# A change to a kernel

A Trainium2 kernel in raw Bass. Each change is traced through the code before it is run; then its result is given, and at the end why.

## The inputs

From the reference program:

~~~python
kernel_name = 'mk_hybrid_d1_jaxref_r8_379b2b'
~~~

The reference program's inputs, by name, type and shape:

~~~text
L0_attn_a_x: float32 [4, 512, 128]
L0_attn_a_Wq: float32 [128, 128]
L0_attn_a_Wk: float32 [128, 128]
L0_attn_a_Wv: float32 [128, 128]
L0_attn_a_Wo: float32 [128, 128]
L0_attn_a_bo: float32 [128]
L0_attn_b_A: float32 [256, 16]
L0_attn_b_Bm: float32 [256, 16]
L0_attn_b_Cm: float32 [16, 256]
L0_attn_b_Dv: float32 [256]
L0_attn_b_W_dt: float32 [256, 1]
L0_attn_b_conv_w: float32 [256, 1, 3]
L0_attn_b_W_in: float32 [512, 128]
L0_attn_b_W_out: float32 [128, 256]
L0_ffn_Wg: float32 [8, 128]
L0_ffn_bg: float32 [8]
L0_ffn_bias: float32 [8]
L0_ffn_W1: float32 [8, 512, 128]
L0_ffn_b1: float32 [8, 512]
L0_ffn_W2: float32 [8, 128, 512]
L0_ffn_b2: float32 [8, 128]
L0_ffn_Ws1: float32 [512, 128]
L0_ffn_bs1: float32 [512]
L0_ffn_Ws2: float32 [128, 512]
L0_ffn_bs2: float32 [128]
~~~

## The kernel

This version passes the check below. Parts that the changes do not touch are left out, as marked.

~~~python
from contextlib import ExitStack
import numpy as np
import concourse.bass as bass
from concourse import mybir
ALU = mybir.AluOpType
ACT = mybir.ActivationFunctionType
AX = mybir.AxisListType
F32 = mybir.dt.float32
F16 = mybir.dt.float16
I32 = mybir.dt.int32
BF16 = mybir.dt.bfloat16
P = 128
D = 128
B = 4
L = 512
# ... lines 16 to 19 left out
MAX_AT = 6 * HD
E = 8
X = E + 1
F = 512
C = F // P
# ... lines 25 to 30 left out
FFNS = 2
# ... lines 32 to 57 left out
def ring_order():
    order = [("xn", 0), ("qk", 0), ("v", 0), ("kT", 0, 0), ("qT", 0, 0), ("kT", 0, 1), ("qT", 0, 1)]
    order += [("S", 0, u) for u in range(3)]
    for n in range(PAIRS):
        a, p = divmod(n, HP)
        after = n + 1 < PAIRS
        if after:
            order += [("S", n + 1, 0), ("S", n + 1, 1)]
        order += [("T", n, 0)]
        if after:
            order += [("S", n + 1, 2)]
        order += [("T", n, 1)]
        if n >= 2 and n % 2 == 0:
            order += [("w", n // 2 - 1)]
        order += [("T", n, 2)]
        if a >= 1 and p == 1:
            order += [("at", a - 1)]
        if a >= 1 and p == 2:
            order += [("wo", a - 1)]
        if a + 1 < B:
            order += {0: [("xn", a + 1)], 1: [("qk", a + 1), ("v", a + 1)],
                      5: [("kT", a + 1, 0), ("qT", a + 1, 0)], 6: [("kT", a + 1, 1), ("qT", a + 1, 1)]}.get(p, [])
    return order + [("w", QUADS - 1), ("at", B - 1), ("wo", B - 1)]
TURN = {unit: i for i, unit in enumerate(ring_order())}
# ... lines 82 to 88 stand in the diff
LAG = 3
WT = 8
WROW = 2 * F
GROUPS = (0, 4, 13, 26, NT)
EXPERTS = (0, 13, 26, NT)
IN_RANGE = "a tile's expert is a count of at most E, its rows lie below E + 1 lists"
BIAS_ROWS = 3 * E * C
S_AT = TILES_OF
ROW_AT = S_AT + NT
BASE_AT = ROW_AT + NT
ONES_AT = BASE_AT + E
MOD_AT = ONES_AT + E
# ... lines 101 to 108 stand in the diff
    order = []
    def of_shared(r, b):
        return [("su", r, b, c) for c in range(C)]
    def of_tiles(r):
        for k in range(NT + LAG):
            if k < NT:
                yield ("tr", r, k)
            if 1 <= k <= NT:
                yield ("up", r, k - 1)
            if k >= LAG:
                yield ("dn", r, k - LAG)
    def of_choice(b):
        return [("gr", 0, b), ("rt", 0, b)]
    order += [("gx", 0, 0), ("gx", 0, 1), ("gg", 0, 0), ("gx", 0, 2), ("gg", 0, 1), ("gg", 0, 2)] + of_choice(0)
    order += of_shared(0, 0) + of_choice(1) + [("gx", 0, 3), ("gg", 0, 3)] + of_choice(2) + of_shared(0, 1) + of_choice(3)
    for b in range(B):
        order += [("sd", 0, b)]
        if b + 2 < B:
            order += of_shared(0, b + 2)
        order += [("ba", 0, b)]
    order += [("wa",), ("sw",)]
# ... lines 130 to 134 left out
    order += [("sx", 0), ("dt", 0)] + of_scan("xc", 0) + of_scan("y", 0) + [("sx", 1)] + of_scan("xc", 1) + [("dt", 1), ("sx", 2)]
    order += [("mo", 0)] + of_scan("y", 1) + [("sx", 3), ("gx", 1, 0), ("dt", 2), ("gg", 1, 0)] + of_scan("y", 2)
    order += half_shared(0, 0) + [("mo", 1), ("gr", 1, 0)] + half_shared(0, 1) + [("rt", 1, 0)] + of_scan("xc", 2)
    order += [("gx", 1, 1), ("sd", 1, 0), ("dt", 3), ("gg", 1, 1)] + half_shared(1, 0) + [("mo", 2)] + of_scan("y", 3)
    order += [("gr", 1, 1)] + half_shared(1, 1) + [("ba", 1, 0)] + of_scan("xc", 3) + [("gx", 1, 2), ("rt", 1, 1), ("sd", 1, 1)]
    order += [("gg", 1, 2)] + half_shared(2, 0) + [("mo", 3), ("gr", 1, 2)] + half_shared(2, 1) + [("ba", 1, 1), ("gx", 1, 3)]
    order += [("rt", 1, 2), ("gg", 1, 3)] + half_shared(3, 0) + [("sd", 1, 2), ("gr", 1, 3)] + half_shared(3, 1)
    order += [("ba", 1, 2), ("rt", 1, 3), ("sd", 1, 3), ("ba", 1, 3)]
# ... lines 143 to 145 left out
def ring_of(unit):
    if unit[0] == "y":
        return "y"
    if unit[0] == "xc" or unit[0] == "su" and unit[1] == 1:
        return "wide"
    if unit[0] in ("sx", "dt", "mo") or unit[0] in ("gx", "gg", "gr", "rt", "sd", "ba") and unit[1] == 1:
        return "rest"
    return "all"
def homes():
    homes, in_ring, in_bank = {}, {ring: 0 for ring in RINGS}, [0] * BANKS
    for unit in bank_order():
        ring = ring_of(unit)
        bank = RINGS[ring][in_ring[ring] % len(RINGS[ring])]
        in_ring[ring] += 1
        in_bank[bank] += 1
        homes[unit] = (bank, in_bank[bank])
    return homes
HOMES = homes()
def bank_of(unit):
    return HOMES[unit][0]
def count_of(unit):
# ... lines 167 to 173 stand in the diff
            return ctx.enter_context(nc.sbuf_tensor(name, shape, dt))
        def sem(name):
            return ctx.enter_context(nc.semaphore(name))
        ps = ctx.enter_context(nc.psum_tensor("ps", [P, 8, 512], F32))
        wqkv = sb("wqkv", [P, 3 * D])
        wo = sb("wo", [P, D])
        bo = sb("bo", [P, D])
        w1 = sb("w1", [P, 2, X, F], F16)
        b1 = sb("b1", [P, X * C])
        w2 = sb("w2", [P, 2, X, C, D], F16)
        b2 = sb("b2", [X, D])
        wg = sb("wg", [P, E])
        gate_rows = sb("gate_rows", [2, TT, E])
        a_mat = sb("a_mat", [P, 2, N])
        bm = sb("bm", [P, 2, N])
        cm = sb("cm", [N, ED])
        wdt = sb("wdt", [P, 2])
        conv = sb("conv", [P, 2, K])
        cos = sb("cos", [P, TT, 2, HD])
        sin = sb("sin", [P, TT, 2, HD])
        ident = sb("ident", [P, P])
        ident16 = sb("ident16", [P, P], BF16)
        neg_eye = sb("neg_eye", [P, 2, P], BF16)
        mask_qk = sb("mask_qk", [P, 2, P], BF16)
        mask_kq = sb("mask_kq", [P, 2, P], BF16)
        ones = sb("ones", [2, P])
        minus_half = sb("minus_half", [P, TT])
        step_inner = sb("step_inner", [P, 2, STEP_AT + N])
        step_w = sb("step_w", [P, STEP_AT + N])
        wa = sb("wa", [N, 1])
        x_all = sb("x_all", [P, B, TT, D])
        bias_rows = sb("bias_rows", [P, P], BF16)
# ... lines 206 to 212 stand in the diff
        sq_sum = sb("sq_sum", [P, TT])
        mean = sb("mean", [P, NORMS, TT])
        spacer = sb("spacer", [P, 1])
        var_eps = sb("var_eps", [P, NORMS, TT])
        rstd = sb("rstd", [P, NORMS, TT])
        shift = sb("shift", [P, NORMS, TT])
        xn = sb("xn", [P, TT, D])
        xnT = sb("xnT", [P, L])
        qk_sb = sb("qk_sb", [P, TT, 2 * D])
        xout = qk_sb[:, 0:2, :].rearrange("p a (b d) -> p (a b) d", d=D)
        rope_c = sb("rope_c", [P, TT, 2 * D])
        rope_s = sb("rope_s", [P, TT, 2 * D])
        q_tok = sb("q_tok", [P, 2, TT, H, W2], BF16)
        k_tok = sb("k_tok", [P, TT, H, W2], BF16)
        row_maxima = sb("row_maxima", [P, TT, H])
        max_rest = sb("max_rest", [P, TT, 2])
        v_flat = sb("v_tok", [P, 2 * TT * HP * VS + VW])
        v_tok = v_flat[:, 0:2 * TT * HP * VS].rearrange("p (a t g w) -> p a t g w", a=2, t=TT, g=HP)
        fold = sb("fold", [P, Q * VW])
        heads_arena = sb("heads_arena", [P, 8192])
# ... lines 233 to 250 left out
        idx = sb("idx", [P, FFNS, B, TT, 2], I32)
        of_row = sb("of_row", [P, TT, 2, E])
        wts_raw = sb("wts_raw", [P, TT, 2])
        wts = sb("wts", [P, FFNS, B, TT, 2])
# ... lines 255 to 257 left out
        goes_to = sb("goes_to", [P, YT], I32)
        arena = sb("arena", [P, 2 * X * F])
        w1_raw = arena[:, 0:X * F].rearrange("p (e f) -> p e f", e=X)
        w2_raw = arena[:, X * F:2 * X * F].rearrange("p (e c d) -> p e c d", e=X, c=C)
# ... lines 262 to 272 left out
        def part(t, at, shape, dt=F32):
            size = int(np.prod(shape)) * (1 if dt == F32 else 2) // (1 if dt == F32 else 4)
# ... lines 275 to 278 left out
        tile_row, weight_row, tile_expert = (weighed[:, NT * i:NT * (i + 1)].bitcast(I32) for i in range(4, 7))
# ... lines 280 to 284 left out
        xrow4 = part(probs_words, 0, [B, TT, ROW], F16)
        xrow4_words = probs_words[:, 0:B * TT * ROW // 2].rearrange("p (a t w) -> p a t w", a=B, t=TT)
# ... lines 287 to 289 left out
        xrow = part(probs_words, 3584, [2, TT, ROW], F16)
        xrow_words = probs_words[:, 3584:3584 + TT * ROW].rearrange("p (a t w) -> p a t w", a=2, t=TT)
# ... lines 292 to 324 left out
        xg = part(qk_words, 0, [XG, ROW], F16)
        xg_words = qk_words[:, 0:XG * ROW // 2].rearrange("p (a w) -> p a w", a=XG)
        over = part(v_words, 1536, [E, TILES_OF])
        past = part(v_words, 1536 + E * TILES_OF, [NT, E])
        rows_dram = [nc.dram_tensor(f"rows_dram{r}", [ROWS, ROW // 2], I32, kind="Internal") for r in range(FFNS)]
        weights_dram = nc.dram_tensor("weights_dram", [X * P, WROW], F16, kind="Internal")
        y_dram = nc.dram_tensor("y_dram", [RESULTS, D], F32, kind="Internal")
# ... lines 332 to 360 left out
        bias_added = sem("bias_added")
        bank_full = [sem(f"bank_full{i}") for i in range(BANKS)]
        bank_free = [sem(f"bank_free{i}") for i in range(BANKS)]
        late_in = sem("late_in")
        goes_to_ready = sem("goes_to_ready")
        scale_rows_ready = sem("scale_rows_ready")
        zeroed = sem("zeroed")
        weights_stored = sem("weights_stored")
        wt_loaded = [sem(f"wt_loaded{i}") for i in range(WT)]
        post_step = sem("post_step")
        xf_ready = sem("xf_ready")
        rows_ready = sem("rows_ready")
        x16_ready = sem("x16_ready")
        sel_ready = sem("sel_ready")
        route_ready = sem("route_ready")
        idx_ready = sem("idx_ready")
        scattered = [sem(f"scattered{b}") for b in range(B)]
        map_ready = sem("map_ready")
        bias_ready = sem("bias_ready")
        own_high_ready = sem("own_high_ready")
        own_low_ready = sem("own_low_ready")
# ... lines 382 to 387 stand in the diff
        combined = sem("combined")
        xsf_ready = sem("xsf_ready")
        residual_ready = sem("residual_ready")
        wb_ready = sem("wb_ready")
        step_ready = sem("step_ready")
        state_ready = sem("state_ready")
        centre_ready = sem("centre_ready")
        diff_ready = sem("diff_ready")
        gate_ready = sem("gate_ready")
        shift_ready = sem("shift_ready")
        win_dv_ready = sem("win_dv_ready")
        far_step = sem("far_step")
        far_combined = sem("far_combined")
        xnT_ready = sem("xnT_ready")
        out_stored = sem("out_stored")
        x_dram = x_in.rearrange("b (t p) d -> b p t d", p=P)
        out_dram = out.rearrange("b (t p) d -> b p t d", p=P)
# ... lines 405 to 411 stand in the diff
            return xf4[:, b] if r == 0 else xf[:, b % 2]
        def x16T_of(r, b):
            return x16T4[:, b] if r == 0 else x16T[:, b % 2]
        def z_of(b):
            return z_odd if b % 2 else z_even
        def hid16_of(b):
            return hid16_odd if b % 2 else hid16_even
        def routeT_of(r, b):
            return routeT4[:, b] if r == 0 else routeT
        def xrow_of(r, b):
            return xrow4[:, b] if r == 0 else xrow[:, b % 2]
        def xrow_words_of(r, b):
            return xrow4_words[:, b] if r == 0 else xrow_words[:, b % 2]
        block = ctx.enter_context(nc.Block())
        def whole(t):
            return t[:] if not isinstance(t, bass.AP) else t
        def whole_row(t):
            return t.rearrange("p e f -> p (e f)" if len(t.shape) == 3 else "p e c d -> p (e c d)")
        def piece_of(t, piece):
            return whole_row(t)[:, piece * PIECE:(piece + 1) * PIECE]
        PV_BANK = 6
        Q2_BANK = 7
        def slot_of(unit):
            return TURN[unit] % RING
        def bank(unit, k=0):
            return 2 * slot_of(unit) + k
        def filled(unit):
            return TURN[unit] // RING + 1
        def half_bank(n):
            return ps[:, Q2_BANK, (n % 2) * (L // 2):(n % 2 + 1) * (L // 2)].bitcast(BF16)
        @block.sync
        def _(sp):
            sp.dma_start(x_all[:, 0], x_dram[0]).then_inc(x_loaded[0], 16)
            sp.dma_start(ident[:], ident_dram).then_inc(ident_in, 16)
            for dst, src in attn_loads:
                sp.dma_start(whole(dst), src).then_inc(consts_in, 16)
            sp.dma_start(x_all[:, 1], x_dram[1]).then_inc(x_loaded[1], 16)
            for dst, src in ffn_loads:
                sp.dma_start(whole(dst), src).then_inc(ffn_in, 16)
            for b in (2, 3):
                sp.dma_start(x_all[:, b], x_dram[b]).then_inc(x_loaded[b], 16)
# ... lines 453 to 466 stand in the diff
                sp.dma_start(of_parts[:, w], w1[:, w]).then_inc(weights_stored, 16)
            sp.wait_ge(roped, B)
            sp.dma_start(win, win_in).then_inc(late_in, 16)
            sp.dma_start(win_rows, win_rows_in).then_inc(late_in, 16)
            sp.dma_start(wout, wout_in).then_inc(late_in, 16)
            sp.dma_start(b1e, b1e_in).then_inc(late_in, 16)
            sp.dma_start(dv_rows, dv_in).then_inc(late_in, 16)
            def tiles(r):
                weights_at, rows_at = [], []
                def numbers(of, top):
                    return nc.values_load_multi_w_load_instructions(of, engines=[mybir.EngineType.SP], min_val=0, max_val=top,
                                                                    skip_runtime_bounds_check_because=IN_RANGE)[1]
                def weights_from(s):
                    end = min([g for g in GROUPS if g > s])
                    weights_at.extend(numbers(weight_row[0:1, s:end], E * P))
                def rows_from(s):
                    end = min([g for g in GROUPS if g > s])
                    rows_at.extend(numbers(tile_row[0:1, s:end], ROWS - P))
                def load_weights(s):
                    if s >= WT:
                        before = ("up", r, s - WT)
                        sp.wait_ge(bank_full[bank_of(before)], count_of(before))
                    sp.dma_start(wt[:, s % WT, :], weights_dram.ap()[bass.ds(weights_at[s], P), :]).then_inc(wt_loaded[s % WT], 16)
                def load_rows(s):
                    n = r * NT + s
                    if n >= XG:
                        sp.wait_ge(goes_to_ready, n - XG + 1)
                        before = ("tr", (n - XG) // NT, (n - XG) % NT)
                        sp.wait_ge(bank_full[bank_of(before)], count_of(before))
                    sp.dma_start(xg_words[:, n % XG, :].bitcast(I32), rows_dram[r].ap()[bass.ds(rows_at[s], P), :]).then_inc(xg_loaded[n % XG], 16)
                sp.wait_ge(map_ready, r + 1)
                sp.wait_ge(weights_stored, 16 * 2)
                weights_from(0)
                sp.wait_ge(bank_full[bank_of(("sd", r, B - 2))], count_of(("sd", r, B - 2)))
# ... lines 501 to 503 left out
                sp.wait_ge(own_low_ready, 2 * (r + 1) * B)
                for b in range(B):
                    sp.wait_ge(scattered[b], 16 * 2 * TT * (r + 1))
# ... lines 507 to 517 left out
                for q in range(YT):
                    sp.wait_ge(y_stored[q], 16 * len(range(q, (r + 1) * NT, YT)))
                for m in range(B * TT):
                    sp.dma_start(yg[:, m // TT, m % TT], y_dram.ap()[SPARE + 2 * P * m:SPARE + 2 * P * (m + 1), :].rearrange("(p k) d -> p k d", k=2)
# ... lines 522 to 524 left out
            for m in range(B * TT):
                sp.wait_ge(combined, NEAR * TT + m + 1)
                sp.dma_start(out_dram[m // TT][:, m % TT], x_all[:, m // TT, m % TT]).then_inc(out_stored, 16)
            sp.wait_ge(out_stored, 16 * B * TT)
        @block.gpsimd
        def _(pool):
# ... lines 531 to 534 left out
            nc.gpsimd.memset(bias_rows[:].bitcast(I32), 0)
# ... lines 536 to 538 left out
            nc.gpsimd.memset(q_tok[:].bitcast(I32), 0)
            nc.gpsimd.memset(k_tok[:].bitcast(I32), 0).then_inc(pads_set, 1)
# ... lines 541 to 551 left out
            def add_bias(a):
                pool.wait_ge(xna_ready, (a + 1) * TT)
                nc.gpsimd.tensor_tensor(x_all[:, a], x_all[:, a], bo[:].unsqueeze(1).broadcast_to([P, TT, D]),
# ... lines 555 to 562 left out
            def rope(a):
# ... lines 564 to 566 left out
                for t in range(TT):
# ... lines 568 to 570 left out
                    def all_heads(table, part):
                        x = table[:, t, :, part]
                        return x.unsqueeze(2).broadcast_to([P, 2, H, x.shape[2]])
# ... lines 574 to 621 left out
            def combine(b):
# ... lines 623 to 625 left out
                far_link(nc.gpsimd.tensor_tensor(yg[:, b], yg[:, b], wts[:, 0, b].unsqueeze(3).broadcast_to([P, TT, 2, D]), ALU.mult), at + 1)
# ... lines 627 to 631 left out
            def bias_table():
                pool.wait_ge(scales_ready, 1)
                pool.wait_ge(late_in, 80)
                rows = slice(0, BIAS_ROWS)
                scaled, rest = (bias_tmp[rows, i * P:(i + 1) * P] for i in range(2))
                high, low = bias_parts[rows, 0, :], bias_parts[rows, 1, :]
                link(nc.gpsimd.tensor_scalar(scaled, b1e, up_scale[rows], X_SCALE, ALU.mult, ALU.mult))
                link(nc.gpsimd.tensor_copy(high, scaled))
                link(nc.gpsimd.tensor_tensor(rest, scaled, high, ALU.subtract))
                link(nc.gpsimd.tensor_copy(low, rest))
                link(nc.gpsimd.tensor_tensor(rest, rest, low, ALU.subtract))
                link(nc.gpsimd.tensor_scalar(rest, rest, grids[rows, PART_AT + 2:PART_AT + 3], None, ALU.mult))
                link(nc.gpsimd.tensor_scalar(scaled, low, grids[rows, PART_AT + 1:PART_AT + 2], None, ALU.mult))
                link(nc.gpsimd.tensor_tensor(rest, rest, scaled, ALU.add))
                link(nc.gpsimd.tensor_scalar(scaled, high, grids[rows, PART_AT:PART_AT + 1], None, ALU.mult))
                nc.gpsimd.tensor_tensor(bias_rows[rows, :], rest, scaled, ALU.add).then_inc(bias_ready, 1)
            def split_rows(r, b):
                g = r * B + b
                pool.wait_ge(xf_ready, TT * (g + 1))
                if r == 0:
                    pool.wait_ge(pv_made, PAIRS - 1)
                elif b >= 2:
                    pool.wait_ge(scattered[b - 2], 16 * 2 * TT * 2)
                high, low = (xrow_of(r, b)[:, :, k * D:(k + 1) * D] for k in range(2))
                link(nc.gpsimd.tensor_copy(high, xf_of(r, b)))
                nc.gpsimd.tensor_tensor(low, xf_of(r, b), high, ALU.subtract).then_inc(rows_ready, 1)
            def scatter(r, b):
                g = r * B + b
                pool.wait_ge(idx_ready, g + 1)
# ... lines 661 to 666 stand in the diff
                def store(s):
# ... lines 668 to 673 stand in the diff
                    store(s)
            for b in range(B - 1):
                next_root()
# ... lines 677 to 683 stand in the diff
            for b in range(1, B):
                scatter(0, b)
            tiles(0)
            scan_norm, last_norm = 2 * B, 3 * B
            root_and_shift(scan_norm)
            combine(2)
            root_and_shift(scan_norm + 1)
            combine(3)
            root_and_shift(scan_norm + 2)
            residual(0)
            root_and_shift(scan_norm + 3)
            residual(1)
            root_and_shift(last_norm)
            split_rows(1, 0)
            residual(2)
            root_and_shift(last_norm + 1)
            scatter(1, 0)
            split_rows(1, 1)
            residual(3)
            root_and_shift(last_norm + 2)
            scatter(1, 1)
# ... lines 705 to 711 left out
        def _(act):
# ... lines 713 to 749 left out
            def take_high_weights(k, piece):
                raw, parts, scale = ((w1_raw, w1, up_scale), (w2_raw, w2, down_scale))[k]
# ... lines 752 to 780 left out
            def take2(unit):
                act.wait_ge(bank_full[bank_of(unit)], count_of(unit))
                return bank_of(unit)
# ... lines 784 to 788 left out
            def tokens_T(b):
                of = take2(("gx", 0, b))
# ... lines 791 to 793 left out
            def tokens_T_high(b):
                of = take2(("gx", 1, b))
                act.wait_ge(x16_ready, B + b - 1)
                nc.scalar.copy(xnT2[:, b % 2, :], ps[:, of, :]).then_inc(xnT_ready, 1)
                if b >= 2:
                    before = ("su", 1, b - 2, C - 1)
                    act.wait_ge(bank_full[bank_of(before)], count_of(before))
# ... lines 801 to 808 left out
            def last_apply(b):
                if b >= 2:
                    before = ("gx", 1, b - 2)
                    act.wait_ge(bank_full[bank_of(before)], count_of(before))
                    act.wait_ge(rows_ready, B + b - 1)
                apply(3 * B + b, x_all[:, b], xf[:, b % 2], xf_ready)
            def gates(r, b):
                g = r * B + b
                of = take2(("gg", r, b))
# ... lines 818 to 821 left out
            def shared_hidden(r, b, of_c=range(C)):
                g = r * B + b
                for c in of_c:
                    of = take2(("su", r, b, c))
                    if c == 0 and g >= 1:
                        act.wait_ge(own_low_ready, 2 * g)
                    nc.scalar.activation(hid[:, c, :], ps[:, of, :], ACT.Gelu, bias=b1[:, E * C + c:E * C + c + 1],
                                         scale=up_back[:]).then_inc(bank_free[of], 1)
                    if c % 2 == 1:
                        act.wait_ge(bank_free[of], count_of(("su", r, b, c)))
                        act.wait_ge(bank_free[bank_of(("su", r, b, c - 1))], count_of(("su", r, b, c - 1)))
                        if g >= 2:
                            before = ("sd", (g - 2) // B, (g - 2) % B)
                            act.wait_ge(bank_full[bank_of(before)], count_of(before))
# ... lines 836 to 840 left out
            def shared_back(r, b):
                g = r * B + b
                of = take2(("sd", r, b))
                if g >= 1:
                    before = ("ba", (g - 1) // B, (g - 1) % B)
                    act.wait_ge(bank_full[bank_of(before)], count_of(before))
                nc.scalar.activation(ownT, ps[:, of, :], ACT.Identity, scale=down_back[:]).then_inc(bank_free[of], 1)
            def route_T(r, b):
                g = r * B + b
                of = take2(("rt", r, b))
                if r == 1 and b >= 1:
                    before = ("ba", r, b - 1)
                    act.wait_ge(bank_full[bank_of(before)], count_of(before))
                nc.scalar.copy(routeT_of(r, b), ps[0:X, of, :]).then_inc(bank_free[of], 1)
            def tiles(r):
                for s in range(NT):
# ... lines 857 to 861 left out
                    act.wait_ge(bank_free[of], count_of(("up", r, s)))
                    if n >= HT:
                        before = ("dn", (n - HT) // NT, (n - HT) % NT)
                        act.wait_ge(bank_full[bank_of(before)], count_of(before))
# ... lines 866 to 875 left out
            def scan_centre(b):
                for c in range(2):
                    of = take2(("xc", b, c))
# ... lines 879 to 882 left out
            def scan_gates(b):
                for c in (1, 0):
# ... lines 885 to 887 left out
                    if b >= 1:
                        before = ("y", b - 1, c)
                        act.wait_ge(bank_free[bank_of(before)], count_of(before))
# ... lines 891 to 963 left out
        def _(pe):
# ... lines 965 to 1003 left out
            def scores(n, u):
# ... lines 1005 to 1010 left out
                for t in MAX_UNITS[u]:
                    keys = P * (t + 1)
                    for h in range(2):
                        rows = slice(W2 * h, W2 * h + MAX_AT)
                        pe.matmul(ps[:, to + h, o:o + keys], q1T[rows, a % 2, p, t * P:(t + 1) * P],
                                  kT[rows, a % 2, p, 0:keys], start=True, stop=False)
                    for r in range(2):
                        for h in range(2):
                            rows = slice(W2 * h, W2 * h + W2)
                            mm = pe.matmul(ps[:, to + h, o + keys - P:o + keys], neg_eye[rows, r, :], mask_qk[rows, r, :],
# ... lines 1021 to 1027 left out
            def scores_T(n, u):
# ... lines 1029 to 1033 left out
                for j in PROB_UNITS[u]:
                    size = L - P * j
                    for h in range(2):
                        rows = slice(W2 * h, W2 * h + MAX_AT + 2)
                        pe.matmul(ps[:, to + h, o:o + size], kT[rows, a % 2, p, j * P:(j + 1) * P],
                                  q2T[rows, n % 2, j * P:L], start=True, stop=False)
                    for r in range(2):
                        for h in range(2):
                            rows = slice(W2 * h, W2 * h + W2)
                            mm = pe.matmul(ps[:, to + h, o:o + P], neg_eye[rows, r, :], mask_kq[rows, r, :],
# ... lines 1044 to 1130 left out
            def give2(unit):
                assert AT[unit] == given[0], unit
                given[0] += 1
                if count_of(unit) > 1:
                    pe.wait_ge(bank_free[bank_of(unit)], count_of(unit) - 1)
                return bank_of(unit)
            def read2(unit):
                pe.wait_ge(bank_free[bank_of(unit)], count_of(unit))
            def full(unit, mm):
                mm.then_inc(bank_full[bank_of(unit)], 1)
# ... lines 1141 to 1154 left out
            def tokens_T(r, b):
                g = r * B + b
                to = give2(("gx", r, b))
# ... lines 1158 to 1162 left out
                full(("gx", r, b), mm)
            def gates(r, b):
                to = give2(("gg", r, b))
                if r == 1:
                    stay_awake(to, 2)
                if r == 0:
                    read2(("gx", r, b))
# ... lines 1170 to 1177 left out
                full(("gg", r, b), mm)
            def ranks(r, b):
                to = give2(("gr", r, b))
# ... lines 1181 to 1184 left out
                pe.matmul(ps[:, to, 0:TT * E], counts[:, 0, :], flat, start=True, stop=False, skip_group_check=True)
                for k in range(TT):
                    mm = pe.matmul(ps[:, to, (k + 1) * E:(TT + 1) * E], counts[:, 1, :], flat[:, 0:(TT - k) * E],
                                   start=False, stop=(k == TT - 1), skip_group_check=True)
                full(("gr", r, b), mm)
            def shared_up(r, b, of_c=range(C)):
                pe.wait_ge(x16_ready, r * B + b + 1)
                for c in of_c:
                    to = give2(("su", r, b, c))
# ... lines 1194 to 1196 left out
                    full(("su", r, b, c), mm)
            def route_T(r, b):
                to = give2(("rt", r, b))
# ... lines 1200 to 1202 left out
                full(("rt", r, b), mm)
            def shared_down(r, b):
                g = r * B + b
                to = give2(("sd", r, b))
# ... lines 1207 to 1213 left out
                full(("sd", r, b), mm)
            def own_outputs(r, b):
                to = give2(("ba", r, b))
                read2(("rt", r, b))
                for t in range(TT):
                    pe.matmul(ps[:, to, t * D:(t + 1) * D], routeT_of(r, b)[:, t * P:(t + 1) * P], b2[:], start=(t == 0), stop=False,
                              skip_group_check=True)
                read2(("sd", r, b))
# ... lines 1222 to 1224 left out
                full(("ba", r, b), mm)
            def experts_of(s, end):
                return list(nc.values_load_multi_w_load_instructions(tile_expert[0:1, s:end], engines=[mybir.EngineType.PE], min_val=0, max_val=E,
                                                                     skip_runtime_bounds_check_because=IN_RANGE)[1])
            def tiles(r, expert):
                pe.wait_ge(bias_ready, 1)
                to = bank_of(("tr", r, 0))
                pe.wait_ge(bank_free[to], count_of(("tr", r, 0)) - 1)
# ... lines 1233 to 1236 left out
                        stay_awake(to, 4)
                        expert.extend(experts_of(EXPERTS[k], EXPERTS[k + 1]))
                for b in range(B - 2, B):
                    pe.wait_ge(scattered[b], 16 * 2 * TT * (r + 1))
                    stay_awake(to, 6 if r == 1 else 2)
                def turn(s):
                    to = give2(("tr", r, s))
                    n = r * NT + s
                    pe.wait_ge(xg_loaded[n % XG], 16 * (n // XG + 1))
                    half = ps[:, to, 0:P].bitcast(F16)
                    for v in range(2):
                        mm = pe.transpose(half[:, v * P:(v + 1) * P], xg[:, n % XG, v * D:(v + 1) * D], ident_f16[:])
                    full(("tr", r, s), mm)
                def up(s):
                    n = r * NT + s
                    to = give2(("up", r, s))
                    pe.matmul(ps[:, to, :], bias_rows[0:BIAS_ROWS, :], which[0:BIAS_ROWS, s, :].unsqueeze(2).broadcast_to([BIAS_ROWS, C, P]),
                              start=True, stop=False, skip_group_check=True)
                    pe.wait_ge(wt_loaded[s % WT], 16 * (r * len(range(s % WT, NT, WT)) + s // WT + 1))
                    read2(("tr", r, s))
# ... lines 1257 to 1262 stand in the diff
                    if s == EXPERTS[2]:
                        expert.extend(experts_of(s, NT))
                    to = give2(("dn", r, s))
                    halves = ps[:, to, 0:2 * D].rearrange("p (w d) -> p w d", w=2)
                    pe.wait_ge(low_t_ready, n + 1)
                    for c in range(C):
                        parts = w2[:, :, bass.ds(expert[s], 1), c, :].rearrange("p w o d -> p w (o d)")
                        pe.matmul(halves, hid16_t[:, n % HT, 0, c * P:(c + 1) * P], parts, start=(c == 0), stop=False, skip_group_check=True)
                        mm = pe.matmul(halves[:, 0, :], hid16_t[:, n % HT, 1, c * P:(c + 1) * P], parts[:, 0, :], start=False,
                                       stop=(c == C - 1), skip_group_check=True)
                    full(("dn", r, s), mm)
                for k in range(NT + LAG):
                    if k < NT:
                        turn(k)
                    if 1 <= k <= NT:
                        up(k - 1)
                    if k >= LAG:
                        down(k - LAG)
            def scan_first(b):
                to = give2(("sx", b))
# ... lines 1283 to 1308 left out
            def scan_conv(b):
                for c in range(2):
                    to = give2(("xc", b, c))
                    read2(("sx", b))
                    mm = pe.matmul(ps[:, to, :], win[:, c * P:(c + 1) * P], xsT[:, b, :], start=True, stop=True)
                    full(("xc", b, c), mm)
# ... lines 1315 to 1320 left out
            def scan_outputs(b):
                pe.wait_ge(state_ready, b + 1)
                for c in range(2):
                    mm = pe.matmul(ps[:, bank_of(("y", b, c)), :], cm[:, c * P:(c + 1) * P], state[:, b % 2, :], start=False, stop=True,
# ... lines 1325 to 1433 left out
        def _(dve):
# ... lines 1435 to 1468 left out
            def rope_first():
                of = take(("qk", 0))
                even, odd = slice(0, HD, 2), slice(1, HD, 2)
                for t in range(TT):
# ... lines 1473 to 1475 left out
                    def all_heads(table, part):
                        x = table[:, t, :, part]
                        return x.unsqueeze(2).broadcast_to([P, 2, H, x.shape[2]])
# ... lines 1479 to 1527 left out
            def divide(g):
# ... lines 1529 to 1534 left out
                nc.vector.tensor_tensor(att[:, :, Q * q * HD:Q * (q + 1) * HD].rearrange("p t (h d) -> p t h d", h=Q),
                                        sums[:, :, :, 0:HD], rec[:].unsqueeze(3).broadcast_to([P, TT, Q, HD]),
# ... lines 1537 to 1548 left out
            def find_tops(k, piece):
# ... lines 1550 to 1552 left out
                nc.vector.tensor_reduce(tops_part[:, n:n + 1], piece_of((w1_raw, w2_raw)[k], piece), AX.X, ALU.max,
                                        apply_absolute_value=True).then_inc(tops_part_ready, 1)
            def join_tops():
                dve.wait_ge(tops_part_ready, 2 * PIECES)
                nc.vector.tensor_reduce(tops[:, 0:2], tops_part[:].rearrange("p (k n) -> p k n", k=2), AX.X, ALU.max)
                nc.vector.tensor_reduce(tops[:, 2:3], b1[:], AX.X, ALU.max,
                                        apply_absolute_value=True).then_inc(tops_found, 1)
            def take_low_weights(k, piece):
                raw, parts, scale = ((w1_raw, w1, up_scale), (w2_raw, w2, down_scale))[k]
# ... lines 1562 to 1565 left out
            def set_bounds():
# ... lines 1567 to 1570 left out
                prep(nc.vector.tensor_scalar(powers[:].bitcast(I32), bounds[:].bitcast(I32), EXPONENT, None,
# ... lines 1572 to 1586 left out
            def take2(unit):
                dve.wait_ge(bank_full[bank_of(unit)], count_of(unit))
                return bank_of(unit)
# ... lines 1590 to 1612 left out
            for n in range(PAIRS):
# ... lines 1614 to 1626 left out
                if n == STATS_IN.get(a):
# ... lines 1628 to 1645 left out
            def tokens_split(b):
                dve.wait_ge(bank_free[bank_of(("gx", 0, b))], count_of(("gx", 0, b)))
# ... lines 1648 to 1650 left out
            def tokens_low(b):
                dve.wait_ge(bank_free[bank_of(("gx", 1, b))], count_of(("gx", 1, b)))
                nc.vector.tensor_tensor(x16T[:, b % 2, 1, :], xnT2[:, b % 2, :], x16T[:, b % 2, 0, :], ALU.subtract).then_inc(x16_ready, 1)
            def choose(r, b):
                g = r * B + b
                sc = score[:, b]
                dve.wait_ge(bank_free[bank_of(("gg", r, b))], count_of(("gg", r, b)))
# ... lines 1658 to 1665 left out
                if g >= 1:
                    for name in ("gr", "rt"):
                        before = (name, (g - 1) // B, (g - 1) % B)
                        dve.wait_ge(bank_full[bank_of(before)], count_of(before))
# ... lines 1670 to 1673 left out
            def place(r, b):
                g = r * B + b
                if b == 0:
                    post_link(nc.vector.tensor_copy(filled_rows[:], grids[:, BASE_AT:BASE_AT + E]))
                of = take2(("gr", r, b))
                earlier = ps[:, of, 0:(TT + 1) * E].rearrange("p (t e) -> p t e", e=E)
                post_link(nc.vector.tensor_tensor(rows_of[:], earlier[:, 0:TT], filled_rows[:].unsqueeze(1).broadcast_to([P, TT, E]),
# ... lines 1681 to 1689 left out
                nc.vector.tensor_copy(xrow_words_of(r, b)[:, :, D + 1], grids[:, TOK_AT + b * TT:TOK_AT + (b + 1) * TT])
                nc.vector.tensor_copy(idx[:, r, b], two_rows[:]).then_inc(idx_ready, 1)
                post_link(nc.vector.tensor_tensor(of_row[:], rows_of[:].unsqueeze(2).broadcast_to([P, TT, 2, E]),
                                                  two_rows[:].unsqueeze(3).broadcast_to([P, TT, 2, E]), ALU.is_equal))
                post_link(nc.vector.tensor_tensor(of_row[:], of_row[:], route[:, :, 0:E].unsqueeze(2).broadcast_to([P, TT, 2, E]),
# ... lines 1695 to 1697 left out
            def map_tiles(r):
                dve.wait_ge(bank_free[bank_of(("gr", r, B - 1))], count_of(("gr", r, B - 1)))
                post_link(nc.vector.tensor_tensor(n_of[:], filled_rows[:], grids[:, BASE_AT:BASE_AT + E], ALU.subtract))
                post_link(nc.vector.tensor_tensor(over[:], n_of[:].unsqueeze(2).broadcast_to([P, E, TILES_OF]),
                                                  grids[:, 0:TILES_OF].unsqueeze(1).broadcast_to([P, E, TILES_OF]), ALU.is_gt))
                post_link(nc.vector.tensor_reduce(tiles_of[:], over[:], AX.X, ALU.add))
                post_link(nc.vector.tensor_tensor_scan(tiles_to[:], grids[:, ONES_AT:ONES_AT + E], tiles_of[:], 0.0, ALU.mult, ALU.add))
                post_link(nc.vector.tensor_tensor(past[:], tiles_to[:].unsqueeze(1).broadcast_to([P, NT, E]),
                                                  grids[:, S_AT:S_AT + NT].unsqueeze(2).broadcast_to([P, NT, E]), ALU.is_le))
                post_link(nc.vector.tensor_reduce(expert_of[:], past[:], AX.X, ALU.add))
                post_link(nc.vector.tensor_tensor(past[:], past[:], tiles_of[:].unsqueeze(1).broadcast_to([P, NT, E]), ALU.mult))
                post_link(nc.vector.tensor_reduce(tiles_past[:], past[:], AX.X, ALU.add))
                post_link(nc.vector.scalar_tensor_tensor(first_row[:], expert_of[:], float(B * L), grids[:, ROW_AT:ROW_AT + NT],
# ... lines 1711 to 1713 left out
                for c in range(C):
                    nc.vector.tensor_scalar(which[:, :, c], expert_of[:], grids[:, MOD_AT + c:MOD_AT + c + 1], None, ALU.is_equal)
# ... lines 1716 to 1725 left out
            def shared_add(r, b):
                x_flat = x_all[:, b].rearrange("p t d -> p (t d)")
                of = take2(("ba", r, b))
                nc.vector.tensor_tensor(x_flat, ps[:, of, :], x_flat, ALU.add).then_inc(bank_free[of], 1)
                dve.wait_ge(bank_free[of], count_of(("ba", r, b)))
            def tiles(r):
                def turned(s):
# ... lines 1733 to 1739 left out
                    if n >= GT:
                        before = ("up", (n - GT) // NT, (n - GT) % NT)
                        dve.wait_ge(bank_full[bank_of(before)], count_of(before))
# ... lines 1743 to 1755 left out
                for k in range(NT + LAG):
# ... lines 1757 to 1760 left out
                    if k >= LAG:
                        results(k - LAG)
# ... lines 1763 to 1786 left out
            def scan_steps(b):
                of = take2(("dt", b))
                dve.wait_ge(step_ready, b + 1)
                dve.wait_ge(bank_free[bank_of(("wa",))], count_of(("wa",)))
                nc.vector.tensor_scalar(decay, step, wa[:, 0:1], None, ALU.mult)
                nc.vector.tensor_tensor(u_in, step, ps[0:N, of, :], ALU.mult).then_inc(bank_free[of], 1)
                dve.wait_ge(bank_free[of], count_of(("dt", b)))
                if b >= 2:
                    dve.wait_ge(bank_full[bank_of(("y", b - 2, 1))], count_of(("y", b - 2, 1)))
                nc.vector.tensor_tensor_scan(state[:, b % 2, :], decay, u_in, 0.0, ALU.mult,
                                             ALU.add).then_inc(state_ready, 1)
            def scan_conv(b):
                for c in range(2):
                    dve.wait_ge(centre_ready, b * 2 + c + 1)
                    ins = nc.vector.scalar_tensor_tensor(xcv[:, b % 2, c, 1:L], ps[:, bank_of(("xc", b, c)), 0:L - 1], conv[:, c, 0:1],
                                                         xcv[:, b % 2, c, 1:L], ALU.mult, ALU.add)
                post_link(ins)
                for c in range(2):
                    of = bank_of(("xc", b, c))
                    ins = nc.vector.scalar_tensor_tensor(xcv[:, b % 2, c, 0:L - 1], ps[:, of, 1:L], conv[:, c, 2:3],
                                                         xcv[:, b % 2, c, 0:L - 1], ALU.mult, ALU.add).then_inc(bank_free[of], 1)
            def scan_diff(b):
                for c in range(2):
                    of = take2(("y", b, c))
                    dve.wait_ge(bank_free[bank_of(("xc", b, c))], count_of(("xc", b, c)))
# ... lines 1812 to 1814 left out
            def scan_z(b):
                for k, c in enumerate((1, 0)):
                    of = bank_of(("y", b, c))
# ... lines 1818 to 1820 left out
                    if b >= 2:
                        dve.wait_ge(bank_full[bank_of(("mo", b - 2))], count_of(("mo", b - 2)))
                    nc.vector.tensor_tensor(z_of(b)[:, c, :], diff[:, c, :], ps[:, of, :], ALU.add).then_inc(bank_free[of], 1)
            def scan_back(b):
# ... lines 1825 to 1828 left out
                dve.wait_ge(bank_free[of], count_of(("mo", b)))
# ... lines 1830 to 1907 left out
                combine(1, b)
def shape_constants():
    inv_freq = (1.0 / np.float32(10000.0) ** (np.arange(0, HD, 2, dtype=np.float32) / np.float32(HD))).astype(np.float32)
    ang = np.arange(L, dtype=np.float32)[:, None] * inv_freq[None, :]
    cos = np.repeat(np.cos(ang), 2, axis=-1)
    sin = np.repeat(np.sin(ang), 2, axis=-1) * np.where(np.arange(HD) % 2 == 0, -1.0, 1.0)
    scale = np.array([1.0 / HD, 1.0])[:, None]
    def table(a):
        a = np.broadcast_to(a.reshape(TT, P, 1, HD), (TT, P, 2, HD)) * scale
        return a.transpose(1, 0, 2, 3).astype(np.float32)
    def halves(a):
        return np.tile(a.reshape(2, W2, P).transpose(1, 0, 2), (2, 1, 1)).astype(mybir.dt.np(BF16))
    later = np.arange(P)[None, :] > np.arange(P)[:, None]
    rows = np.arange(P)
    grids = np.zeros((P, GRIDS), np.float32)
    grids[:, 0:TILES_OF] = P * np.arange(TILES_OF)
    grids[:, S_AT:S_AT + NT] = np.arange(NT)
    grids[:, ROW_AT:ROW_AT + NT] = P * np.arange(NT)
    grids[:, BASE_AT:BASE_AT + E] = B * L * np.arange(E)
    grids[:, ONES_AT:ONES_AT + E] = 1.0
    for c in range(C):
# ... lines 1929 to 1939 stand in the diff
        "neg_eye": halves(NEG_ROOT * np.eye(P)),
        "mask_qk": halves(-NEG_ROOT * later), "mask_kq": halves(-NEG_ROOT * later.T),
    }
def kernel(**inputs):
    import concourse.bacc as bacc
    from concourse.bass_utils import run_bass_kernel_spmd
    a = {k: np.asarray(v) for k, v in inputs.items()}
    w1 = np.concatenate([a["L0_ffn_W1"], a["L0_ffn_Ws1"][None]], 0)
    w2 = np.concatenate([a["L0_ffn_W2"], a["L0_ffn_Ws2"][None]], 0)
    b1 = np.concatenate([a["L0_ffn_b1"], a["L0_ffn_bs1"][None]], 0)
    b2 = np.concatenate([a["L0_ffn_b2"], a["L0_ffn_bs2"][None]], 0)
    arrays = {
        "x": a["L0_attn_a_x"],
        "wqkv": np.concatenate([a["L0_attn_a_Wq"].T, a["L0_attn_a_Wk"].T, a["L0_attn_a_Wv"].T], 1),
        "wo": a["L0_attn_a_Wo"].T,
        "bo": np.repeat(a["L0_attn_a_bo"][None], P, 0),
        "w1": w1.transpose(2, 0, 1),
        "b1": b1.reshape(X * C, P).T,
        "w2": w2.reshape(X, D, C, P).transpose(3, 0, 2, 1),
        "b2": b2,
        "wg": a["L0_ffn_Wg"].T,
        "gate_rows": np.repeat(np.stack([a["L0_ffn_bg"], a["L0_ffn_bias"]])[:, None], TT, 1),
# ... lines 1962 to 1964 left out
        "dv": np.repeat(a["L0_attn_b_Dv"][None], P, 0),
# ... lines 1966 to 1970 left out
        "b1e": np.tile(a["L0_ffn_b1"].reshape(E * C, P), (3, 1)),
# ... lines 1972 to 1975 left out
    for name, v in arrays.items():
        v = np.ascontiguousarray(v)
# ... lines 1978 to 1983 left out
~~~

## The check

Each version is built for the chip and then run in the instruction-level simulator with its race detector on. The run must end, and the outputs must be finite and agree with the reference within bounds. A version can fail by a data race, a semaphore race, a deadlock, NaN or inf, wrong values, a read of memory that it has not written, or a refusal by the build. The simulator fills memory that was never written with NaN and refuses most reads of bytes that still belong to an earlier tile.

## Change 1, to the kernel above

~~~diff
--- before.py
+++ after.py
@@ -82,7 +82,7 @@
 NT = 2 * B * L // P + E - 1
 ROWS = 17 * 1024
 ROW = 2 * D + 4
-SPARE = ROWS + 2
+SPARE = 8 * P + 2
 RESULTS = SPARE + 2 * B * L
 TILES_OF = B * L // P
 XG, GT, HT, YT = 7, 3, 3, 8
@@ -101,8 +101,19 @@
 PART_AT = MOD_AT + C
 TOK_AT = PART_AT + 3
 FILL_AT = TOK_AT + B * TT
-GRIDS = FILL_AT + ROW
+FILLS = 8
+GRIDS = FILL_AT + ROW // 2 + 2 * (FILLS - 1)
 NEAR = 2
+BEHIND = {
+    (0, 0): {2: ("su", 0, 0, 3), 4: ("rt", 0, 1), 5: ("gx", 0, 3), 6: ("gg", 0, 3)},
+    (0, 1): {2: ("rt", 0, 2), 4: ("su", 0, 1, 1), 6: ("gr", 0, 3), 7: ("rt", 0, 3)},
+    (0, 2): {3: ("sd", 0, 0), 4: ("su", 0, 2, 1), 5: ("su", 0, 2, 3), 7: ("ba", 0, 0)},
+    (0, 3): {2: ("sd", 0, 1), 4: ("su", 0, 3, 3), 5: ("ba", 0, 1), 7: ("sd", 0, 2)},
+    (1, 0): {2: ("y", 2, 1), 3: ("xc", 2, 1), 4: ("gx", 1, 1), 6: ("sd", 1, 0), 7: ("dt", 3)},
+    (1, 1): {2: ("rt", 1, 1), 4: ("sd", 1, 1), 6: ("gg", 1, 2), 7: ("su", 1, 2, 1)},
+    (1, 2): {2: ("gx", 1, 3), 3: ("rt", 1, 2), 4: ("gg", 1, 3), 5: ("su", 1, 3, 1), 7: ("sd", 1, 2)},
+    (1, 3): {2: ("sd", 1, 3)},
+}
 NORMS = 8
 BANKS = 8
 def bank_order():
@@ -167,7 +178,7 @@
     return HOMES[unit][1]
 def hybrid_block_kernel(nc, x_in, wqkv_in, wo_in, bo_in, w1_in, b1_in, w2_in, b2_in, wg_in, gate_rows_in,
                         a_in, bm_in, cm_in, dv_in, wdt_in, conv_in, win_in, win_rows_in, wout_in, b1e_in, grids_in,
-                        counts_in, spare_in,
+                        counts_in,
                         cos_in, sin_in, fold_in, ident_dram, neg_eye_in, mask_qk_in, mask_kq_in, out):
     with ExitStack() as ctx:
         def sb(name, shape, dt=F32):
@@ -206,7 +217,6 @@
         grids = sb("grids", [P, GRIDS])
         counts = sb("counts", [P, 2, P], BF16)
         ident_f16 = sb("ident_f16", [P, P], F16)
-        spare = sb("spare", [P, ROWS // P])
         stats = sb("stats", [P, TT, 6])
         mean_sum = sb("mean_sum", [P, TT])
         mean_dif = sb("mean_dif", [P, TT])
@@ -382,6 +392,7 @@
         xg_loaded = [sem(f"xg_loaded{i}") for i in range(XG)]
         high_t_ready = sem("high_t_ready")
         low_t_ready = sem("low_t_ready")
+        quarter_up = sem("quarter_up")
         y_stored = [sem(f"y_stored{i}") for i in range(YT)]
         gathered = [sem(f"gathered{i}") for i in range(B * TT)]
         first_added = sem("first_added")
@@ -405,7 +416,7 @@
         attn_loads = [(wqkv, wqkv_in), (cos, cos_in), (sin, sin_in), (fold, fold_in), (neg_eye, neg_eye_in), (mask_qk, mask_qk_in),
                       (mask_kq, mask_kq_in), (wo, wo_in), (bo, bo_in)]
         ffn_loads = [(wg, wg_in), (gate_rows, gate_rows_in), (w1_raw, w1_in),
-                     (b1, b1_in), (w2_raw, w2_in), (b2, b2_in), (grids, grids_in), (counts, counts_in), (spare, spare_in)]
+                     (b1, b1_in), (w2_raw, w2_in), (b2, b2_in), (grids, grids_in), (counts, counts_in)]
         scan_loads = [(a_mat, a_in), (bm, bm_in), (cm, cm_in), (wdt, wdt_in), (conv, conv_in),
                       ]
         def xf_of(r, b):
@@ -453,14 +464,11 @@
             for dst, src in scan_loads:
                 sp.dma_start(whole(dst), src).then_inc(scan_in, 16)
             sp.wait_ge(ffn_in, 16 * len(ffn_loads))
-            fill = grids[:, FILL_AT:FILL_AT + ROW].bitcast(I32)
             for r in range(FFNS):
-                sp.dma_start(rows_dram[r].ap().rearrange("(n p k) d -> p n (k d)", p=P, k=2),
-                             fill.unsqueeze(1).broadcast_to([P, ROWS // (2 * P), ROW])).then_inc(zeroed, 16)
-            sp.wait_ge(zeroed, 16 * FFNS)
-            for r in range(FFNS):
-                sp.dma_start(rows_dram[r].ap().rearrange("(n p) d -> p n d", p=P)[:, :, D + 1:D + 2],
-                             spare[:].bitcast(I32).unsqueeze(2), allow_slow_non_contiguous=True).then_inc(zeroed, 16)
+                for i in range(FILLS):
+                    fill = grids[:, FILL_AT + 2 * i:FILL_AT + 2 * i + ROW // 2].bitcast(I32)
+                    sp.dma_start(rows_dram[r].ap().rearrange("(n p k) d -> p k n d", p=P, k=FILLS)[:, i],
+                                 fill.unsqueeze(1).broadcast_to([P, ROWS // (FILLS * P), ROW // 2])).then_inc(zeroed, 16)
             of_parts = weights_dram.ap().rearrange("(x p) (w f) -> p w x f", p=P, w=2)
             sp.wait_ge(low_ready, PIECES)
             for w in range(2):
@@ -661,6 +669,9 @@
                 pool.wait_ge(rows_ready, g + 1)
                 for t in range(TT):
                     for k in range(2):
+                        unit = BEHIND[r, b].get(2 * t + k)
+                        if unit is not None:
+                            pool.wait_ge(bank_full[bank_of(unit)], count_of(unit))
                         nc.gpsimd.indirect_dma_start(rows_dram[r].ap(), bass.IndirectOffsetOnAxis(ap=idx[:, r, b, t, k:k + 1], axis=0),
                                                      xrow_words_of(r, b)[:, t, :].bitcast(I32), None).then_inc(scattered[b], 16)
             def tiles(r):
@@ -668,6 +679,7 @@
                     n = r * NT + s
                     pool.wait_ge(goes_to_ready, n + 1)
                     pool.wait_ge(bank_free[bank_of(("dn", r, s))], count_of(("dn", r, s)))
+                    pool.wait_ge(quarter_up, r * NT + min(s + LAG + 2, NT))
                     nc.gpsimd.indirect_dma_start(y_dram.ap(), bass.IndirectOffsetOnAxis(ap=goes_to[:, n % YT:n % YT + 1], axis=0),
                                                  y_t[:, n % YT, :], None).then_inc(y_stored[n % YT], 16)
                 for s in range(NT):
@@ -677,7 +689,7 @@
             for b in range(B - 1):
                 split_rows(0, b)
             bias_table()
-            pool.wait_ge(zeroed, 16 * 2 * FFNS)
+            pool.wait_ge(zeroed, 16 * FFNS * FILLS)
             next_root()
             scatter(0, 0)
             split_rows(0, 3)
@@ -1257,6 +1269,8 @@
                     for c in range(C):
                         for w, v in PRODUCTS:
                             mm = pe.matmul(ps[:, to, c * P:(c + 1) * P], w1t[:, s % WT, w, c * P:(c + 1) * P], xgT[:, n % GT, v, :], start=False, stop=(v == 1), skip_group_check=True)
+                        if c == 0:
+                            mm.then_inc(quarter_up, 1)
                     full(("up", r, s), mm)
                 def down(s):
                     n = r * NT + s
@@ -1929,11 +1943,11 @@
         grids[:, MOD_AT + c] = np.where((rows < BIAS_ROWS) & (rows % C == c), rows // C % E, -1)
     grids[:, PART_AT:PART_AT + 3] = rows[:, None] // (E * C) == np.arange(3)[None, :]
     grids[:, TOK_AT:TOK_AT + B * TT] = SPARE + 2 * (rows[:, None] + P * np.arange(B * TT))
-    for i in range(2):
-        grids[:, FILL_AT + i * ROW // 2 + D] = ROWS
+    for i in range(FILLS):
+        grids[:, FILL_AT + D + 2 * i] = ROWS
+        grids[:, FILL_AT + D + 2 * i + 1] = 2 + FILLS * rows + i
     return {
         "grids": grids, "counts": np.stack([later, np.ones((P, P))], 1).astype(mybir.dt.np(BF16)),
-        "spare": (2 + rows[:, None] + P * np.arange(ROWS // P)).astype(np.float32),
         "cos": table(cos), "sin": table(sin),
         "fold": np.tile(np.eye(Q * VW, dtype=np.float32).reshape(2, 2, VW, Q * VW).transpose(1, 0, 2, 3).reshape(Q * VW, Q * VW), (2, 1)),
         "ident": np.eye(P, dtype=np.float32),
~~~

### Trace

1. The diff, in order.
- `SPARE` goes from ROWS + 2 to 8 * P + 2 = 1026, and `RESULTS` shrinks with it.
- `GRIDS` tail becomes ROW // 2 + 14 words. `BEHIND` is a table of PE units.
- The `spare` input, SBUF tensor and load are removed.
- Semaphore `quarter_up` is new.
- Sync fills `rows_dram` with 8 DMAs per round instead of a fill, a wait and a patch.
- Pool `scatter` gains waits on `bank_full`.
- Pool `store` gains a wait on `quarter_up`, and the `zeroed` count changes.
- PE `up` increments `quarter_up` at c == 0.
- Constants: words D + 2i and D + 2i + 1 of the fill.

2. Do the fill windows stay inside `grids`? ROW = 260, so a window has 130 words. Window 7 starts at FILL_AT + 14 and ends before FILL_AT + 144. GRIDS = FILL_AT + 130 + 14 = FILL_AT + 144. The last constant is written at FILL_AT + 128 + 14 + 1 = FILL_AT + 143, so it fits exactly.

3. Does each row get the right tail? Window i, word 128, is FILL_AT + D + 2i = ROWS. Word 129 is 2 + 8p + i. The DRAM view `"(n p k) d -> p k n d"` has n = 17408 / 1024 = 17, and `[:, i]` gives [128, 17, 130], matching the source broadcast [128, 17, 130]. Row 1024n + 8p + i thus holds 2 + (row mod 1024), from 2 to 1025. SPARE = 1026 starts just above.

4. Windows i > 0 carry the tails of windows below i inside their token data, in words 114 to 127 for i = 7. Can padding turn into inf? 17408.0 is 0x46880000, halves 6.53 and 0. Values up to 1025 have high halves 0x4000 to 0x4480. Low halves are 0, 0x8000, 0x4000, 0xC000 or 0x2000: at 512 to 1023 only two integer bits reach the low half. All are finite with magnitude at most 6.53. They land in the low part of the padding token only. A token is one column of `xgT`, so its garbage stays in its own output row. The scales of the hidden layer are left out; magnitudes this small do not suggest an fp16 overflow.

5. Counts of `zeroed`: 2 rounds * 8 DMAs * 16 = 256, and Pool waits for 16 * 2 * 8 = 256. The removed intermediate wait ordered fill before patch on the same words. The new DMAs write disjoint rows, so nothing needs it. `ffn_loads` loses one entry, and the sync wait uses its length. The argument list and the constant dictionary both lose `spare` between counts and cos.

6. Does a `BEHIND` wait in round 0 close a cycle? Pool does three `next_root`, splits 0 to 2, `bias_table`, the wait on `zeroed`, the fourth `next_root`, then `scatter(0, 0)`. That waits ("su",0,0,3), ("rt",0,1), ("gx",0,3), ("gg",0,3). Batch 3's root precedes it. `split_rows(0, 3)` follows, but PE's gx and gg for batch 3 are not shown to need it. `scatter(0, 3)` waits up to ("sd",0,2), which stands before ("wa",) and all tiles. No printed wait of these units asks for a scatter.

7. Round 1: `scatter(1, 0)` waits y(2,1), xc(2,1), gx(1,1), sd(1,0), dt(3). Root last_norm + 1 is before it. dt(3) precedes mo(2) in PE order. `scatter(1, 1)` waits rt(1,1), sd(1,1), gg(1,2), su(1,2,1). Root last_norm + 2 precedes it, and `last_apply(2)` needs `rows_ready` B + 1 = 5, met by `split_rows(1, 0)`. For batch 3, `last_apply(3)` needs 6, met by `split_rows(1, 1)`, also before. The Pool tail for `scatter(1, 2)` is left out, so the place of root last_norm + 3 cannot be checked. Each wait names a single increment chain by PE on one bank semaphore.

8. `quarter_up`: `store(0)` waits 5, which is up(4). `store(20)` waits 25, up(24). `store(34)` through `store(38)` wait 39, and round 1 ends at 78. PE gives 39 per round, on the last c == 0 product; `full` is attached to the c == 3 product, another instruction. Can up(s + 4) need store(s)? Reuse of `goes_to` and `y_t` has depth YT = 8, so tile s + 4 needs at most store(s - 4). `xg` reuse has depth 7 and waits on `goes_to_ready` and tr, not on stores. `wt` waits on up(s - 8). The slack is enough: no cycle.

9. Do padding destinations still differ? Within a tile of 128 consecutive rows, row mod 1024 is unique, so one indirect DMA names no row twice. Across tiles they were unique over all 17408 rows; now expert bases, multiples of 2048, all fold onto the same 1024. An expert with 500 rows pads rows 500 to 511, and a next expert with 505 pads 505 to 511: both name y rows 507 to 513. Such tiles lie about 4 apart.

10. What orders those two stores? Slot reuse orders store n behind n - 8 only. `bank_free` is raised here by DVE and `quarter_up` by PE, neither by a DMA's completion. The Trainium skill's DMA page says two DMAs on one engine or queue are not ordered in their writes. So the two writes to rows 507 to 513 are unordered if the routing gives such counts. Values are harmless: results are read from row SPARE up. Whether this becomes a reported race depends on the routing of the drawn inputs and on how indirect destinations are compared, neither of which is printed.

11. Reads of `yg` start at SPARE + 2 * P * m, with `TOK_AT` giving SPARE + 2 * token, so all 4096 result rows are named. Between rounds, `y_stored` waits for every store of the round before the reads.

12. Weighing: windows, counts and the waits that can be traced all close. The riskiest new access is the overlapping write of spare rows in `y_dram`. It cannot affect an output, since line `y_dram.ap()[SPARE + 2 * P * m:...` reads above it, yet nothing orders it when two experts pad the same offset within 8 tiles. The forecast leans to a pass, with a data race as the main alternative.

Verdict before the run: it passes the check (chance of passing: 60 in 100).

### Result

The version failed with a data race.

~~~text
RaceCondition: Single-core race (core 0)
WRITE(y_dram) without proper synchronization with prior op WRITE(y_dram) that updates y_stored7 to 64, but this WRITE only waited on y_stored7 >= 48. Both are SDMA packets (numbered per (queue, engine) ring, over the whole run, in the order their producers registered them): prior is packet #63 on SWDGE queue 0 (qPoolDynamic) engine 8; current is packet #68 on SWDGE queue 0 (qPoolDynamic) engine 8: same ring (engine 8), but no packet from #63 up to (not including) #68 carries DMB or WB, and a bit on the later packet itself orders nothing before it. Remedy: DMB or WB on the earlier packet (or on [cut]
Prior Instruction I-2012 :  PL DMACopy out=[dt.float32@y_dram_set:[[128, 5122], [1, 128]]] in=[dt.float32@arena_set+8960:[[9216, 128], [1, 128]], dt.int32@goes_to_set+7:[[8, 128], [1, 1]], R[Pool_last_index_2010]] queue=qPoolDynamic mode=Copy oob_is_err=True cce_op=AluOpType.bypass single_packet=False ant_dge_precooked=False  update:S[y_stored7]+=16
Current Instruction I-2042 :  PL DMACopy out=[dt.float32@y_dram_set:[[128, 5122], [1, 128]]] in=[dt.float32@arena_set+8576:[[9216, 128], [1, 128]], dt.int32@goes_to_set+4:[[8, 128], [1, 1]], R[Pool_last_index_2040]] queue=qPoolDynamic mode=Copy oob_is_err=True cce_op=AluOpType.bypass single_packet=False ant_dge_precooked=False  update:S[y_stored4]+=16
~~~

## Trying a fix

Steps 9 and 10 found it. In slots 7 and 4 of `YT` = 8, `y_stored7` to 64 is store 31 and I-2042 is store 36, matching packets #63 and #68. Only `y_stored7` >= 48, store 23, was waited for. The end of the message is cut.

~~~diff
--- before.py
+++ after.py
@@ -681,4 +681,6 @@
                     pool.wait_ge(bank_free[bank_of(("dn", r, s))], count_of(("dn", r, s)))
                     pool.wait_ge(quarter_up, r * NT + min(s + LAG + 2, NT))
+                    if n >= 1:
+                        pool.wait_ge(y_stored[(n - 1) % YT], 16 * ((n - 1) // YT + 1))
                     nc.gpsimd.indirect_dma_start(y_dram.ap(), bass.IndirectOffsetOnAxis(ap=goes_to[:, n % YT:n % YT + 1], axis=0),
                                                  y_t[:, n % YT, :], None).then_inc(y_stored[n % YT], 16)
~~~

Each store now waits for the full count of the store before it, so all stores to `y_dram` form one chain, across the rounds too. Store 32 waits for `y_stored7` >= 64, which covers store 36. The awaited DMA is already issued and the next increment of its semaphore comes after the wait, so neither a cycle nor a semaphore race should arise. Round 1, with its `BEHIND` waits and left-out Pool tail, may still hide a fault. Chance of passing: 86 in 100.

The patched version passed the check.

The run confirms that the unordered stores to `y_dram` were the only fault the check still met; the patched version was not run on a chip. The chain adds more order than needed: stores whose rows differ now wait for each other as well, so no two of them are in flight together. The folded destinations and the 8 fills stay. No second place to mend shows in the printed lines.

## Why change 1 failed

The check counts two DMA writes to the same bytes, such as these stores', as a race unless something orders them, for example a wait or a barrier, and within one ring a write after an earlier write is not ordered. The removed `spare` column gave all 17408 rows their own destination, so padding never met padding. On a chip the overlapping writes are as unordered, but the `yg` loads start at `SPARE`, so no output reads those rows.

The trace in hindsight. The forecast was wrong, though steps 9 and 10 reached the fault and step 12 restated it: "nothing orders it when two experts pad the same offset within 8 tiles". Step 12 still chose a pass because the values are harmless, yet the check lists a race as a failure by itself.

Step 9 treated the overlap as a coincidence of two experts' row counts and left out the trailing tiles. `NT` is 39, and the tiles beyond the lists are padding throughout. If each expert ends in a partial tile, eight padded tails fall into eight blocks of 128. Any trailing tile makes a ninth. With none, all 39 tiles belong to experts, but eight list lengths in tiles that differ mod 8 sum to 4 mod 8, while 39 is 7. So some pair shares a block, and tails in one block meet at its last row. Before the patch, a distance of eight tiles or more ordered them. A shorter one may have too: step 10 says that slot reuse orders store n behind n - 8 only and sets `quarter_up` aside, but tile s + 4 can itself have waited for store s - 4, as step 8 notes, and `quarter_up` then hands that wait on to store s. Whether it does rests on the left-out lines of `turned`. At the end of a round the `min` with `NT` shortens this: store 36 waits only for up(38), which reaches store 30 at most and not store 31. Under the condition of partial tiles the printed constants show the shared block; the distance depends on the routing.

To carry over. When a change shrinks a dump area for padding writes, count every padded tile, trailing ones included, against its distinct addresses within the reuse depth of the stores. An unordered write-write overlap fails this check even when nothing reads the bytes.
